# A change to a kernel

A Trainium2 kernel in Tile for eight cores. Each change is traced through the code before it is run; then its result is given, and at the end why.

## The inputs

From the reference program:

~~~python
kernel_name = 'mk_recurrent_d2_jaxref_r8_a46f0c'
~~~

The reference program's inputs, by name, type and shape, before any split over the cores:

~~~text
L0_attn_hidden_states: bfloat16 [8, 512, 256]
L0_attn_Wq: bfloat16 [256, 2048]
L0_attn_Wk: bfloat16 [256, 1024]
L0_attn_Wv: bfloat16 [256, 1024]
L0_attn_Wg: bfloat16 [256, 8]
L0_attn_Wc: bfloat16 [2048, 256]
L0_attn_bc: bfloat16 [256]
L0_ffn_Wr: bfloat16 [32, 256]
L0_ffn_br: bfloat16 [32]
L0_ffn_W1: bfloat16 [32, 128, 256]
L0_ffn_W2: bfloat16 [32, 256, 128]
L0_ffn_Ws1: bfloat16 [256, 256]
L0_ffn_Ws2: bfloat16 [256, 256]
L1_attn_Wu: bfloat16 [256, 256]
L1_attn_bu: bfloat16 [256]
L1_attn_Wv: bfloat16 [256, 256]
L1_attn_bv: bfloat16 [256]
L1_attn_Wg1: bfloat16 [64, 256]
L1_attn_bg1: bfloat16 [64]
L1_attn_Wg2: bfloat16 [256, 64]
L1_attn_bg2: bfloat16 [256]
L1_attn_conv_w: bfloat16 [256, 1, 3]
L1_attn_conv_b: bfloat16 [256]
L1_ffn_w_router: bfloat16 [256, 16]
L1_ffn_we1: bfloat16 [16, 256, 128]
L1_ffn_we3: bfloat16 [16, 256, 128]
L1_ffn_we2: bfloat16 [16, 128, 256]
L1_ffn_ws1: bfloat16 [256, 512]
L1_ffn_ws3: bfloat16 [256, 512]
L1_ffn_ws2: bfloat16 [512, 256]
~~~

## The kernel

This version passes the check below.

~~~python
from concourse import mybir
import concourse.bass as bass
from concourse.masks import make_identity
BF = mybir.dt.bfloat16
F32 = mybir.dt.float32
AF = mybir.ActivationFunctionType
ALU = mybir.AluOpType
AX = mybir.AxisListType
PSUM = bass.MemoryType.PSUM
DRAM = bass.MemoryType.DRAM
def input_shard_spec():
    return {"L0_attn_hidden_states": (("core_a", "core_b", "hbm"), None, None)}
def kernel(tc, ins, outs):
    nc = tc.nc
    V, S, G, T = nc.vector, nc.scalar, nc.gpsimd, nc.tensor
    out = outs[0]
    def evac(eng, dst, src):
        if eng == "V":
            V.tensor_copy(dst, src)
        else:
            S.activation(dst, src, AF.Copy)
    with (
        tc.tile_pool(name="w", bufs=1) as w,
        tc.tile_pool(name="wk", bufs=2) as wk,
        tc.tile_pool(name="dr", bufs=1, space=DRAM) as dr,
        tc.tile_pool(name="psA", bufs=2, space=PSUM) as psA,
        tc.tile_pool(name="psC", bufs=2, space=PSUM) as psC,
        tc.tile_pool(name="psD", bufs=1, space=PSUM) as psD,
    ):
        def A(name="A"):
            return psA.tile([128, 1024], F32, tag="A", name=name)
        def C(name="C"):
            return psC.tile([128, 512], F32, tag="C", name=name)
        def D(i, name="D", bf=False):
            return psD.tile([128, 1024] if bf else [128, 512], BF if bf else F32, tag="D%d" % i, name=name)
        def Cb(name="Cb"):
            return psC.tile([128, 1024], BF, tag="C", name=name)
        def W(shape, dt, name, tag=None):
            return w.tile(shape, dt, name=name, tag=tag or name)
        def load(name, shape, ap, tag=None):
            t = W(shape, BF, name, tag)
            nc.sync.dma_start(out=t[:], in_=ap)
            return t
        def load_T(name, src, rows, cols):
            t = W([128, cols // 128, rows], BF, name)
            nc.sync.dma_start_transpose(out=t[:], in_=src[:, :])
            return t
        x_in = ins["L0_attn_hidden_states"]
        xb = load("xb", [128, 4, 256], x_in.rearrange("o (a p) c -> p (o a) c", p=128))
        wg = load("wg", [128, 2, 8], ins["L0_attn_Wg"].rearrange("(k p) n -> p k n", p=128))
        wrT = load_T("wrT", ins["L0_ffn_Wr"], 32, 256)
        br = load("br", [1, 32], ins["L0_ffn_br"].rearrange("(o n) -> o n", o=1))
        wkv = W([128, 2, 2, 1024], BF, "wkv", "t_kv")
        wkk, wv = wkv[:, 0], wkv[:, 1]
        nc.sync.dma_start(out=wkk, in_=ins["L0_attn_Wk"].rearrange("(k p) n -> p k n", p=128))
        wq = load("wq", [128, 2, 2048], ins["L0_attn_Wq"].rearrange("(k p) n -> p k n", p=128), "t_q")
        nc.sync.dma_start(out=wv, in_=ins["L0_attn_Wv"].rearrange("(k p) n -> p k n", p=128))
        Ld = {}
        Ld["wuT"] = load_T("wuT", ins["L1_attn_Wu"], 256, 256)
        Ld["wvT"] = load_T("wvT", ins["L1_attn_Wv"], 256, 256)
        Ld["wg1T"] = load_T("wg1T", ins["L1_attn_Wg1"], 64, 256)
        wg2 = load("wg2", [128, 2, 64], ins["L1_attn_Wg2"].rearrange("(k p) n -> p k n", p=128))
        cwt = load("cwt", [128, 2, 3], ins["L1_attn_conv_w"].rearrange("(k p) o n -> p k (o n)", p=128))
        Ld["cb"] = load("cb", [1, 256], ins["L1_attn_conv_b"].rearrange("(o n) -> o n", o=1))
        b4 = W([128, 4, 2], BF, "b4")
        with nc.allow_non_contiguous_dma(reason="small bias loads"):
            for i, n in enumerate(("L1_attn_bu", "L1_attn_bv", "L1_attn_bg2")):
                nc.sync.dma_start(out=b4[:, i, :], in_=ins[n].rearrange("(k p) -> p k", p=128))
            nc.sync.dma_start(out=b4[0:64, 3, 0:1], in_=ins["L1_attn_bg1"].rearrange("(p o) -> p o", o=1))
        Ld["wr1"] = load("wr1", [128, 2, 16], ins["L1_ffn_w_router"].rearrange("(k p) n -> p k n", p=128))
        w1T = W([128, 2, 32, 128], BF, "w1T")
        nc.sync.dma_start_transpose(out=w1T[:].rearrange("p k e m -> p k (e m)"),
                                    in_=ins["L0_ffn_W1"].rearrange("e m d -> (e m) d"))
        w2T = W([128, 32, 256], BF, "w2T")
        nc.sync.dma_start_transpose(out=w2T[:].rearrange("p e d -> p (e d)").unsqueeze(1),
                                    in_=ins["L0_ffn_W2"].rearrange("e d m -> (e d) m"))
        wc = load("wc", [128, 16, 256], ins["L0_attn_Wc"].rearrange("(h p) n -> p h n", p=128))
        bc = load("bc", [1, 256], ins["L0_attn_bc"].rearrange("(o n) -> o n", o=1))
        ws1T = load_T("ws1T", ins["L0_ffn_Ws1"], 256, 256)
        ws2T = load_T("ws2T", ins["L0_ffn_Ws2"], 256, 256)
        ident = W([128, 128], BF, "ident")
        make_identity(nc, ident[:])
        ones1 = W([1, 128], BF, "ones1")
        V.memset(ones1[:], 1.0)
        mhalf = W([128, 4], F32, "mhalf")
        V.memset(mhalf[:], -0.5)
        v = W([128, 4, 8, 129], BF, "v", "t_v")
        V.memset(v[:, :, :, 128:129], 1.0)
        offt = W([8, 1], F32, "offt")
        OFF = 6.906768
        V.memset(offt[:], OFF)
        identf = W([8, 8], F32, "identf")
        make_identity(nc, identf[:])
        class LN:
            def __init__(self, src, a0, dst, nm):
                self.src, self.a0, self.dst = src, a0, dst
                self.st = W([128, 2, 6], F32, nm + "st")
                self.mv = W([128, 2, 2], F32, nm + "mv")
                self.rs = W([128, 2], F32, nm + "rs")
            def stats(self, i):
                V.bn_stats(self.st[:, i, :], self.src[:, self.a0 + i, :])
            def aggr(self):
                for i in range(2):
                    V.bn_aggr(self.mv[:, i, :], self.st[:, i, :])
                V.tensor_scalar(self.rs[:], self.mv[:, :, 1], 1e-5, None, op0=ALU.add)
            def rstd(self):
                G.tensor_tensor(self.rs[:], self.rs[:], mhalf[:, 0:2], op=ALU.pow)
            def norm(self):
                for i in range(2):
                    V.tensor_scalar(self.dst[:, self.a0 + i, :], self.src[:, self.a0 + i, :],
                                    self.mv[:, i, 0:1], self.rs[:, i:i + 1], op0=ALU.subtract, op1=ALU.mult)
        def tr_half(src, a0, p):
            for k in range(2):
                for i in range(2):
                    T.transpose(p[:, k * 256 + i * 128:k * 256 + (i + 1) * 128],
                                src[:, a0 + i, k * 128:(k + 1) * 128], ident[:])
        def tr_evac(eng, dst, off, p):
            evac(eng, dst[:, :, off:off + 256], p[:, 0:512].rearrange("p (k t) -> p k t", k=2))
        def flat(t):
            return t.rearrange("p a b -> p (a b)")
        xn = W([128, 4, 256], BF, "xn", "t_xn")
        xT = W([128, 2, 512], BF, "xT0")
        lns = [LN(xb, 2 * hf, xn, "n0%d" % hf) for hf in range(2)]
        for f in ("stats0", "stats1", "aggr", "rstd", "norm"):
            for ln in lns:
                if f[:-1] == "stats":
                    ln.stats(int(f[-1]))
                else:
                    getattr(ln, f)()
        for hf in range(2):
            p = Cb("xTp")
            tr_half(xn, 2 * hf, p)
            tr_evac("VA"[hf], xT, hf * 256, p)
        gam = W([8, 2, 512], F32, "gam", "sa1")
        ga, gm = gam[:, 0, :], gam[:, 1, :]
        lg = W([8, 512], F32, "lg")
        lg3 = W([96, 512], BF, "lg3")
        lm = W([8, 512], BF, "lm")
        sel = W([96, 8, 128], BF, "sel")
        ng = W([128, 4, 8], F32, "ng")
        GA = W([128, 8, 384], BF, "GA", "t_GA")
        GB = W([128, 8, 896], BF, "GB")
        blkA = ((0, 0, 256, 0), (1, 128, 256, 256))
        blkB = ((0, 256, 512, 0), (1, 256, 512, 256), (2, 256, 512, 512), (3, 384, 512, 768))
        gp = C("gp")
        for k in range(2):
            T.matmul(gp[0:8, :], wg[:, k, :], xT[:, k, :], start=k == 0, stop=k == 1)
        S.activation(ga, gp[0:8, :], AF.Abs, bias=offt[:])
        V.tensor_scalar(gm, gp[0:8, :], OFF, 0.0, op0=ALU.add, op1=ALU.min)
        S.activation(ga, ga, AF.Exp, scale=-1.0)
        S.activation(ga, ga, AF.Ln, bias=1.0)
        G.memset(lg3[:], 0.0)
        G.memset(sel[:], 0.0)
        for q in range(3):
            G.affine_select(sel[:], sel[:], pattern=[[-1, 8], [0, 128]], compare_op=ALU.not_equal, fill=1.0,
                            base=-32 * q, channel_multiplier=1)
        def fg_scan():
            V.tensor_tensor_scan(lg[:], gm, ga, 0.0, op0=ALU.add, op1=ALU.subtract)
            V.tensor_copy(lg3[0:8, :], lg[:])
            V.tensor_tensor(ga, lg[:], lg3[0:8, :], op=ALU.subtract)
            V.tensor_copy(lm[:], ga)
            V.tensor_tensor(lg3[64:72, :], ga, lm[:], op=ALU.subtract)
            V.tensor_copy(lg3[32:40, :], lm[:])
        ngp = [None]
        def fg_tr():
            ngp[0] = C("ngp")
            for j in range(4):
                T.transpose(ngp[0][:, j * 8:(j + 1) * 8], lg[:, j * 128:(j + 1) * 128], identf[:])
        def fg_ng():
            V.tensor_scalar(ng[:].rearrange("p a b -> p (a b)"), ngp[0][:, 0:32], -1.0, None, op0=ALU.mult)
        def gates(hf, h, ring):
            Gt, blk = (GA, blkA) if hf == 0 else (GB, blkB)
            p = D(ring, "lgp")
            T.matmul(p[:, 0:256], sel[:, h, :], lg3[:, hf * 256:(hf + 1) * 256], start=True, stop=True)
            for (j, t0, t1, o) in blk:
                S.activation(Gt[:, h, o:o + t1 - t0], p[:, t0 - hf * 256:t1 - hf * 256], AF.Exp,
                             bias=ng[:, j, h:h + 1])
                if t0 <= j * 128:
                    m = (j + 1) * 128 - t0
                    d = Gt[:, h, o:o + m]
                    G.affine_select(d, d, pattern=[[1, m]], compare_op=ALU.is_ge, fill=0.0,
                                    base=t0 - j * 128, channel_multiplier=-1)
        xnl = W([128, 4, 256], BF, "xnl", "t_xl")
        xn32 = W([128, 4, 256], F32, "xn32", "kc")
        xTl = W([128, 2, 512], BF, "xTl", "t_xTl")
        nb = W([128, 4], F32, "nb")
        def rt_lo(hf):
            mv, rs = lns[hf].mv, lns[hf].rs
            n = nb[:, 2 * hf:2 * hf + 2]
            V.scalar_tensor_tensor(n, mv[:, :, 0], -1.0, rs[:], op0=ALU.mult, op1=ALU.mult)
            for i in range(2):
                a = 2 * hf + i
                G.tensor_scalar(xn32[:, a, :], xb[:, a, :], rs[:, i:i + 1], nb[:, a:a + 1],
                                op0=ALU.mult, op1=ALU.add)
                G.tensor_tensor(xnl[:, a, :], xn32[:, a, :], xn[:, a, :], op=ALU.subtract)
        def rt_tr(hf):
            p = Cb("xTlp")
            tr_half(xnl, 2 * hf, p)
            tr_evac("A", xTl, hf * 256, p)
        sg = W([128, 4, 8, 4], F32, "sg")
        sgf = sg[:].rearrange("p a g e -> p (a g e)")
        def rt_mm():
            rp = C("rp")
            for a in range(4):
                o = rp[:, a * 32:(a + 1) * 32]
                for k in range(2):
                    T.matmul(o, xT[:, k, a * 128:(a + 1) * 128], wrT[:, k, :], start=k == 0, stop=False)
                    T.matmul(o, xTl[:, k, a * 128:(a + 1) * 128], wrT[:, k, :], start=False, stop=False)
                T.matmul(o, ones1[:], br[:], start=False, stop=True)
            S.activation(sgf, rp[:, 0:128], AF.Exp, scale=-1.0)
        t4 = W([128, 8, 32], F32, "t4")
        gw = W([128, 4, 8], F32, "gw")
        m8 = W([128, 4, 8], F32, "m8")
        gk = W([128, 4, 8], F32, "gk")
        ms = W([128, 4, 32], F32, "ms")
        m8b = W([128, 4, 8], F32, "m8b")
        ek = W([128, 4, 32], F32, "ek")
        rsum = W([128, 4], F32, "rsum")
        gate = W([128, 4, 32], BF, "gate")
        gT = W([32, 512], BF, "gT")
        gTd = dr.tile([32, 512], BF, name="gTd")
        def rt_1():
            V.tensor_scalar(sgf, sgf, 1.0, None, op0=ALU.add)
            V.reciprocal(sgf, sgf)
        sg3 = sg[:].rearrange("p a g e -> p (a g) e")
        def rt_2():
            a0, a1, a2, a3 = (sg3[:, :, i] for i in range(4))
            V.tensor_tensor(t4[:, 0, :], a0, a1, op=ALU.max)
            V.tensor_tensor(t4[:, 1, :], a0, a1, op=ALU.min)
            V.tensor_tensor(t4[:, 2, :], a2, a3, op=ALU.max)
            V.tensor_tensor(t4[:, 3, :], a2, a3, op=ALU.min)
            V.tensor_tensor(t4[:, 4, :], t4[:, 0, :], t4[:, 2, :], op=ALU.add)
            V.tensor_tensor(t4[:, 5, :], t4[:, 0, :], t4[:, 1, :], op=ALU.add)
            V.tensor_tensor(t4[:, 6, :], t4[:, 2, :], t4[:, 3, :], op=ALU.add)
            V.tensor_tensor(t4[:, 4, :], t4[:, 4, :], t4[:, 5, :], op=ALU.max)
            V.tensor_tensor(gw[:].rearrange("p a g -> p (a g)"), t4[:, 4, :], t4[:, 6, :], op=ALU.max)
        def rt_3():
            for a in range(4):
                V.max(m8[:, a, :], gw[:, a, :])
            V.tensor_tensor(gk[:], gw[:], m8[:, :, 3:4].to_broadcast([128, 4, 8]), op=ALU.is_ge)
            V.tensor_tensor(ms[:].rearrange("p a (g e) -> p (a g) e", e=4), sg3,
                            gk[:].rearrange("p a g -> p (a g)").unsqueeze(2).to_broadcast([128, 32, 4]), op=ALU.mult)
        def rt_4():
            for a in range(4):
                V.max(m8b[:, a, :], ms[:, a, :])
            V.tensor_tensor(ek[:], ms[:], m8b[:, :, 5:6].to_broadcast([128, 4, 32]), op=ALU.is_ge)
            V.tensor_tensor(ms[:], ms[:], ek[:], op=ALU.mult)
        def rt_5():
            V.reduce_sum(rsum[:], ms[:], axis=AX.X)
            V.tensor_scalar(rsum[:], rsum[:], 1e-20, None, op0=ALU.add)
            V.reciprocal(rsum[:], rsum[:])
            V.scalar_tensor_tensor(gate[:], ms[:], 2.5, rsum[:].unsqueeze(2).to_broadcast([128, 4, 32]),
                                   op0=ALU.mult, op1=ALU.mult)
        def load_gates(src, e, hf):
            t = wk.tile([128, 16, 256], BF, name="gb")
            nc.sync.dma_start(
                out=t[:],
                in_=src[e:e + 16, hf * 256:(hf + 1) * 256].unsqueeze(0).to_broadcast([128, 16, 256]))
            return t
        gbs = {}
        def rt_6():
            gtp = Cb("gtp")
            for a in range(4):
                T.transpose(gtp[0:32, a * 128:(a + 1) * 128], gate[:, a, :], ident[:])
            V.tensor_copy(gT[:], gtp[0:32, 0:512])
            nc.sync.dma_start(out=gTd[:], in_=gT[:])
            gbs[0, 0] = load_gates(gTd, 0, 0)
            gbs[0, 1] = load_gates(gTd, 16, 0)
        bias = W([128, 4, 2], F32, "bias")
        hb = W([128, 2], F32, "hb")
        dg = W([128, 2, 3, 128], BF, "dg")
        cwf = W([128, 2, 3], F32, "cwf")
        wg2T = W([64, 2, 128], BF, "wg2T")
        def l1_const():
            V.tensor_copy(bias[:, 0:3, :], b4[:, 0:3, :])
            V.tensor_copy(bias[0:64, 3, 0:1], b4[0:64, 3, 0:1])
            V.tensor_scalar(hb[:], bias[:, 2, :], 0.5, None, op0=ALU.mult)
            V.tensor_copy(cwf[:], cwt[:])
            for k in range(2):
                for t in range(3):
                    G.tensor_scalar(dg[:, k, t, :], ident[:], cwf[:, k, t:t + 1], 1.0, op0=ALU.mult, op1=ALU.mult)
            wtp = Cb("wtp")
            for k in range(2):
                T.transpose(wtp[0:64, k * 128:(k + 1) * 128], wg2[:, k, :], ident[:])
            V.tensor_copy(wg2T[:].rearrange("p a b -> p (a b)"), wtp[0:64, 0:256])
        kT = W([128, 8, 512], BF, "kT")
        qT = W([128, 16, 512], BF, "qT", "sh1")
        def proj(eng, dst, wt, hp):
            p = A("pj")
            for i in range(2):
                for k in range(2):
                    T.matmul(p[:, i * 512:(i + 1) * 512], wt[:, k, (2 * hp + i) * 128:(2 * hp + i + 1) * 128],
                             xT[:, k, :], start=k == 0, stop=k == 1)
            evac(eng, dst[:, 2 * hp:2 * hp + 2, :].rearrange("p a b -> p (a b)"), p[:])
        def proj_v(eng, a):
            p = A("vp")
            for i in range(2):
                for k in range(2):
                    T.matmul(p[:, i * 512:(i + 1) * 512], xT[:, k, a * 128:(a + 1) * 128],
                             wv[:, k, i * 512:(i + 1) * 512], start=k == 0, stop=k == 1)
            evac(eng, v[:, a, :, 0:128], p[:].rearrange("p (h d) -> p h d", d=128))
        def gA(h):
            return lambda: gates(0, h, h % 2)
        tiles = [(proj, kT, wkk, i) for i in range(4)] + [(proj, qT, wq, i) for i in range(8)] + \
            [(proj_v, a) for a in range(4)]
        engs = "VVAVAVAAVAAVAVAA"
        steps = {0: [lambda: rt_lo(0), lambda: rt_lo(1)], 2: [fg_scan], 4: [fg_tr, lambda: rt_tr(0)], 5: [fg_ng, lambda: rt_tr(1)],
                 6: [rt_mm, gA(0)], 7: [rt_1, gA(1)], 8: [rt_2, gA(2)], 9: [rt_3, gA(3)], 10: [rt_4, gA(4)],
                 11: [rt_5, gA(5)], 12: [rt_6, gA(6)], 13: [gA(7)], 14: [l1_const]}
        for n, (t, e) in enumerate(zip(tiles, engs)):
            t[0](e, *t[1:])
            for f in steps.get(n, ()):
                f()
        SC = 1.0 / (128.0 ** 0.5)
        yTs = {}
        def attn_S(hf, h, r):
            p = A("S")
            if hf == 0:
                a = wk.tile([128, 2, 384], BF, name="at0", tag="at", bufs=4)
                for r in range(2):
                    for (j, t0, t1, o) in blkA:
                        T.matmul(p[:, r * 512 + o:r * 512 + o + t1 - t0], kT[:, h, j * 128:(j + 1) * 128],
                                 qT[:, 2 * h + r, t0:t1], start=True, stop=True)
                S.activation(a[:], p[:].rearrange("p (r n) -> p r n", r=2)[:, :, 0:384], AF.Square, scale=SC)
                V.tensor_tensor(a[:], a[:], GA[:, h, :].unsqueeze(1).to_broadcast([128, 2, 384]), op=ALU.mult)
                return [a[:, 0, :], a[:, 1, :]]
            a = wk.tile([128, 896], BF, name="at1", tag="at", bufs=4)
            for (j, t0, t1, o) in blkB:
                T.matmul(p[:, o:o + t1 - t0], kT[:, h, j * 128:(j + 1) * 128],
                         qT[:, 2 * h + r, t0:t1], start=True, stop=True)
            S.activation(a[:], p[:, 0:896], AF.Square, scale=SC)
            V.tensor_tensor(a[:], a[:], GB[:, h, :], op=ALU.mult)
            return [a[:]]
        def attn_V(hf, h, a):
            if h == 0:
                yTs[hf] = wk.tile([128, 8, 4, 128], BF, name="yT", bufs=1)
            yT = yTs[hf]
            blk = blkA if hf == 0 else blkB
            yb = wk.tile([128, 2, 2, 128], BF, name="yb")
            rn = wk.tile([128, 2, 2], F32, name="rn")
            for i in range(2):
                it = 2 * hf + i
                p = C("y")
                for r in range(2):
                    for (j, t0, t1, o) in blk:
                        if j > it:
                            continue
                        c = o + it * 128 - t0
                        T.matmul(p[:, r * 129:(r + 1) * 129], a[r][:, c:c + 128], v[:, j, h, :],
                                 start=j == 0, stop=j == it)
                pv = p[:, 0:258].rearrange("p (c d) -> p c d", d=129)
                V.tensor_scalar(rn[:, i, :], pv[:, :, 128], 1e-6, None, op0=ALU.add)
                V.reciprocal(rn[:, i, :], rn[:, i, :])
                V.tensor_tensor(yb[:, i, :, :], pv[:, :, 0:128],
                                rn[:, i, :].unsqueeze(2).to_broadcast([128, 2, 128]), op=ALU.mult)
            nc.sync.dma_start_transpose(out=yT[:, h, :, :], in_=yb[:].rearrange("p i r d -> p (i r d)"))
        def moe0_up(hf, g):
            n = 4 if g < 8 else 2
            p = A("h")
            for i in range(n):
                for k in range(2):
                    l = w1T[:, k, 4 * g + i, :] if g < 8 else ws1T[:, k, i * 128:(i + 1) * 128]
                    T.matmul(p[:, i * 256:(i + 1) * 256], l, xT[:, k, hf * 256:(hf + 1) * 256],
                             start=k == 0, stop=k == 1)
            q = wk.tile([128, 1024], BF, name="q", bufs=4)
            r = wk.tile([128, 1024], BF, name="r", bufs=3)
            S.activation(r[:, 0:n * 256], p[:, 0:n * 256], AF.Relu)
            V.tensor_tensor(q[:, 0:n * 256], r[:, 0:n * 256], r[:, 0:n * 256], op=ALU.mult)
            if g < 8:
                o = 4 * (g % 4)
                G.tensor_tensor(q[:], q[:], gbs[hf, g // 4][:, o:o + 4, :].rearrange("p a b -> p (a b)"), op=ALU.mult)
            return q
        accs = {}
        def moe0_down(hf, g, q):
            if g == 0:
                accs[hf] = D(hf, "acc")
            acc = accs[hf]
            n = 4 if g < 8 else 2
            for i in range(n):
                for a in range(2):
                    T.matmul(acc[:, a * 256:(a + 1) * 256], q[:, i * 256 + a * 128:i * 256 + (a + 1) * 128],
                             w2T[:, 4 * g + i, :] if g < 8 else ws2T[:, i, :],
                             start=g == 0 and i == 0 and a == 0, stop=g == 8 and i == n - 1,
                             skip_group_check=True)
        x1 = W([128, 4, 256], F32, "x1")
        zT = W([128, 2, 514], BF, "zT", "t_xTl")
        xn1 = W([128, 4, 256], BF, "xn1", "t_xl")
        cTd = dr.tile([16, 512], BF, name="cTd")
        cT = W([16, 512], BF, "cT")
        go = W([128, 2, 512], BF, "go")
        kc = W([128, 2, 512], F32, "kc")
        zr = W([128, 256], F32, "zr")
        V.memset(zr[:], 0.0)
        cbs = {}
        def chain(hf):
            sl = wk.tile([128, 2, 256], F32, name="sl", tag="r", bufs=3)
            S.activation(flat(sl[:]), accs[hf][:], AF.Silu)
            yield
            p = D(hf, "wcp")
            ln = LN(x1, 2 * hf, xn1, "n1%d" % hf)
            def wc_mm(c):
                o = p[:, c * 256:(c + 1) * 256]
                T.matmul(o, ones1[:], bc[:], start=True, stop=False)
                for h in range(16):
                    T.matmul(o, yTs[hf][:, h // 2, 2 * c + h % 2, :], wc[:, h, :], start=False, stop=h == 15)
            def resid(c):
                V.tensor_tensor(sl[:, c, :], p[:, c * 256:(c + 1) * 256], sl[:, c, :], op=ALU.mult)
                V.tensor_tensor(x1[:, 2 * hf + c, :], sl[:, c, :], xb[:, 2 * hf + c, :], op=ALU.add)
                ln.stats(c)
            wc_mm(0)
            yield
            wc_mm(1)
            resid(0)
            yield
            if hf == 0:
                V.memset(zT[:, :, 0:1], 0.0)
                V.memset(zT[:, :, 513:514], 0.0)
            resid(1)
            ln.aggr()
            yield
            ln.rstd()
            yield
            ln.norm()
            yield
            p = D(hf, "xTp1", True)
            tr_half(xn1, 2 * hf, p)
            yield
            tr_evac("A", zT, 1 + hf * 256, p)
            yield
            rp = D(hf, "rp1")
            for a in range(2):
                t0 = 1 + (2 * hf + a) * 128
                for k in range(2):
                    T.matmul(rp[:, a * 16:(a + 1) * 16], zT[:, k, t0:t0 + 128], Ld["wr1"][:, k, :],
                             start=k == 0, stop=k == 1)
            yield
            def w2(nm, n=16):
                return wk.tile([128, 2, n], F32, name=nm, bufs=1)
            lo, n8, dd, mk, th = w2("lo"), w2("n8", 8), w2("dd"), w2("mk"), w2("th")
            V.tensor_copy(flat(lo[:]), rp[:, 0:32])
            for a in range(2):
                V.max(n8[:, a, :], lo[:, a, :])
            V.tensor_tensor(dd[:], lo[:], n8[:, :, 0:1].to_broadcast([128, 2, 16]), op=ALU.subtract)
            V.tensor_tensor(mk[:], lo[:], n8[:, :, 3:4].to_broadcast([128, 2, 16]), op=ALU.is_ge)
            yield
            S.activation(th[:], dd[:], AF.Tanh, scale=0.5)
            yield
            V.tensor_scalar(dd[:], th[:], -1.0, 1.0, op0=ALU.mult, op1=ALU.add)
            V.reciprocal(dd[:], dd[:])
            V.scalar_tensor_tensor(dd[:], th[:], 1.0, dd[:], op0=ALU.add, op1=ALU.mult)
            V.tensor_tensor(dd[:], dd[:], mk[:], op=ALU.mult)
            rs1 = wk.tile([128, 2], F32, name="rs1", bufs=1)
            V.reduce_sum(rs1[:], dd[:], axis=AX.X)
            V.reciprocal(rs1[:], rs1[:])
            cw = wk.tile([128, 2, 16], BF, name="cw", bufs=1)
            V.scalar_tensor_tensor(cw[:], dd[:], 0.8, rs1[:].unsqueeze(2).to_broadcast([128, 2, 16]),
                                   op0=ALU.mult, op1=ALU.mult)
            yield
            ctp = D(hf, "ctp", True)
            for a in range(2):
                T.transpose(ctp[0:16, a * 128:(a + 1) * 128], cw[:, a, :], ident[:])
            yield
            h = slice(hf * 256, (hf + 1) * 256)
            V.tensor_copy(cT[:, h], ctp[0:16, 0:256])
            nc.sync.dma_start(out=cTd[:, h], in_=cT[:, h])
            cbs[hf] = load_gates(cTd, 0, hf)
            yield
        def l1_attn(hf):
            z = zT[:, :, 1 + hf * 256:1 + (hf + 1) * 256]
            p = C("hg")
            for k in range(2):
                T.matmul(p[0:64, 0:256], Ld["wg1T"][:, k, :], z[:, k, :], start=k == 0, stop=k == 1)
            yield
            hg = wk.tile([64, 256], BF, name="hg", bufs=1)
            S.activation(hg[:], p[0:64, 0:256], AF.Relu, bias=bias[0:64, 3, 0:1])
            yield
            p = C("g2")
            for m in range(2):
                T.matmul(p[:, m * 256:(m + 1) * 256], wg2T[:, m, :], hg[:], start=True, stop=True)
            yield
            gt = wk.tile([128, 2, 256], F32, name="gt", tag="r", bufs=3)
            for m in range(2):
                S.activation(gt[:, m, :], p[:, m * 256:(m + 1) * 256], AF.Tanh, bias=hb[:, m:m + 1], scale=0.5)
            yield
            G.tensor_scalar(gt[:], gt[:], 1.0, 1.0, op0=ALU.mult, op1=ALU.add)
            ps = []
            for u, wt in enumerate((Ld["wuT"], Ld["wvT"])):
                p = C("uv")
                for m in range(2):
                    for k in range(2):
                        T.matmul(p[:, m * 256:(m + 1) * 256], wt[:, k, m * 128:(m + 1) * 128], z[:, k, :],
                                 start=k == 0, stop=k == 1)
                ps.append(p)
                yield
            uv = [wk.tile([128, 2, 256], F32, name="uv%d" % u, tag="at", bufs=4) for u in range(2)]
            for u in range(2):
                for m in range(2):
                    V.scalar_tensor_tensor(uv[u][:, m, :], ps[u][:, m * 256:(m + 1) * 256], bias[:, u, m:m + 1],
                                           gt[:, m, :], op0=ALU.add, op1=ALU.mult)
                yield
            h = slice(hf * 256, (hf + 1) * 256)
            for m in range(2):
                V.tensor_tensor_scan(kc[:, m, h], uv[0][:, m, :], zr[:],
                                     0.0 if hf == 0 else kc[:, m, 255:256], op0=ALU.add, op1=ALU.add)
            yield
            V.scalar_tensor_tensor(go[:, :, h], kc[:, :, h], 0.25, uv[1][:], op0=ALU.mult, op1=ALU.mult)
            yield
        sa1 = W([128, 4, 256], F32, "sa1")
        def l1_mix(hf):
            p = C("s1p")
            for c in range(2):
                a = 2 * hf + c
                o = p[:, c * 256:(c + 1) * 256]
                T.matmul(o, ones1[:], Ld["cb"][:], start=True, stop=False, skip_group_check=True)
                for k in range(2):
                    for t in range(3):
                        T.matmul(o[:, k * 128:(k + 1) * 128], zT[:, k, a * 128 + t:a * 128 + t + 128], dg[:, k, t, :],
                                 start=False, stop=False, skip_group_check=True)
                for k in range(2):
                    T.matmul(o, go[:, k, a * 128:(a + 1) * 128], Ld["wuT"][:, k, :], start=False, stop=k == 1,
                             skip_group_check=True)
            yield
            evac("A", flat(sa1[:, 2 * hf:2 * hf + 2, :]), p[:])
            yield
        def moe1_up(t0, n, g):
            ne = 512 // n
            z = zT[:, :, 1 + t0:1 + t0 + n]
            p = A("ab")
            sh = g * ne >= 16
            for u in range(2):
                for i in range(ne):
                    x = g * ne + i - (16 if sh else 0)
                    for k in range(2):
                        l = (Ld["s1"], Ld["s3"])[u][:, k, x * 128:(x + 1) * 128] if sh else (Ld["e1"], Ld["e3"])[u][:, x, k, :]
                        T.matmul(p[:, u * 512 + i * n:u * 512 + (i + 1) * n], l, z[:, k, :],
                                 start=k == 0, stop=k == 1)
            r = wk.tile([128, ne, n], BF, name="r1", tag="r", bufs=3)
            S.activation(flat(r[:]), p[:, 0:512], AF.Silu)
            q = wk.tile([128, 512], BF, name="q1", tag="q", bufs=4)
            if not sh:
                c = t0 % 256
                V.tensor_tensor(r[:], r[:], cbs[t0 // 256][:, ne * g:ne * (g + 1), c:c + n], op=ALU.mult)
                V.tensor_tensor(q[:], p[:, 512:1024], flat(r[:]), op=ALU.mult)
            else:
                V.scalar_tensor_tensor(q[:], p[:, 512:1024], 0.2, flat(r[:]), op0=ALU.mult, op1=ALU.mult)
            return q
        def moe1_down(t0, n, g, q):
            ne = 512 // n
            if g == 0:
                accs["l1", t0] = D(1 if t0 == 256 else 0, "bcc")
            acc = accs["l1", t0]
            for i in range(ne):
                x = g * ne + i
                for a in range(n // 128):
                    o = i * n + a * 128
                    T.matmul(acc[:, a * 256:(a + 1) * 256], q[:, o:o + 128],
                             Ld["e2"][:, x, :] if x < 16 else Ld["s2"][:, x - 16, :],
                             start=x == 0 and a == 0, stop=x == 19, skip_group_check=True)
        def l1_tail(t0, n):
            acc = accs["l1", t0]
            a0, na = t0 // 128, n // 128
            sl = wk.tile([128, 2, 256], F32, name="sl", tag="r", bufs=3)
            mine = wk.tile([128, 512], BF, name="mine", tag="yb")
            for c in range(na):
                S.activation(sl[:, c, :], acc[:, c * 256:(c + 1) * 256], AF.Silu)
                V.tensor_tensor(sl[:, c, :], sl[:, c, :], sa1[:, a0 + c, :], op=ALU.mult)
                V.tensor_tensor(mine[:, c * 256:(c + 1) * 256], sl[:, c, :], x1[:, a0 + c, :], op=ALU.add)
            ev = Ld["every"][:, a0 * 2048:(a0 + na) * 2048].rearrange("p (r f) -> p r f", r=8)
            with tc.collective(replica_groups=[list(range(8))], shared_outs=[ev], sems=1) as cc:
                (recv,) = cc.sems
                inc = cc.remote_dma_broadcast_einops(ev, mine[:, 0:na * 256], remote_sem=recv, repeat="R p f -> S p R f")
                cc.wait_inc(recv, inc, acquire=[ev])
            for c in range(na):
                a = a0 + c
                nc.sync.dma_start(out=out[:, a * 128:(a + 1) * 128, :].rearrange("r p c -> p r c"),
                                  in_=ev.rearrange("p r (a c) -> p r a c", a=na)[:, :, c, :])
        def load_e13():
            e1 = W([128, 16, 2, 128], BF, "e1", "t_q")
            e3 = W([128, 16, 2, 128], BF, "e3", "t_kv")
            for t, n in ((e1, "L1_ffn_we1"), (e3, "L1_ffn_we3")):
                for k in range(2):
                    nc.sync.dma_start(out=t[:, :, k, :], in_=ins[n][:, k * 128:(k + 1) * 128, :].rearrange("e p h -> p e h"))
            Ld["e1"], Ld["e3"] = e1, e3
        def load_e2():
            Ld["e2"] = W([128, 16, 256], BF, "e2", "t_GA")
            nc.sync.dma_start(out=Ld["e2"][:], in_=ins["L1_ffn_we2"].rearrange("e p d -> p e d"))
        def load_ss():
            ss = W([128, 3, 1024], BF, "ss", "t_v")
            Ld["s1"] = ss[:, 0, :].rearrange("p (k n) -> p k n", k=2)
            Ld["s3"] = ss[:, 1, :].rearrange("p (k n) -> p k n", k=2)
            Ld["s2"] = ss[:, 2, :].rearrange("p (k n) -> p k n", k=4)
            for i, k in ((1, 2), (3, 2), (2, 4)):
                nc.sync.dma_start(out=Ld["s%d" % i], in_=ins["L1_ffn_ws%d" % i].rearrange("(k p) n -> p k n", p=128))
            Ld["every"] = W([128, 8192], BF, "every", "sh1")
        def gb_load(hf, i):
            gbs[hf, i] = load_gates(gTd, 16 * i, hf)
        items = [("0", hf, g) for hf in range(2) for g in range(9)]
        items += [("1", 0, 256, g) for g in range(10)]
        items += [("1", 256, 128, g) for g in range(5)] + [("1", 384, 128, g) for g in range(5)]
        N = len(items)
        at, qs = {}, {}
        live = []
        def pump():
            if live:
                try:
                    next(live[0])
                except StopIteration:
                    live.pop(0)
                    pump()
        def values(n):
            if 0 <= n < N and items[n][0] == "0" and items[n][2] < 8:
                attn_V(items[n][1], items[n][2], at.pop(n))
        def down(n):
            if 0 <= n < N:
                it = items[n]
                if it[0] == "0":
                    moe0_down(it[1], it[2], qs.pop(n))
                else:
                    moe1_down(it[1], it[2], it[3], qs.pop(n))
        for n in range(N + 2):
            it = items[n] if n < N else None
            if n == 0:
                load_e13()
            if n == 5:
                gb_load(1, 0)
            if n == 9:
                gb_load(1, 1)
                load_e2()
            if n == 18:
                load_ss()
            if it is None:
                pump()
                values(n - 1)
                down(n - 2)
            elif it[0] == "0":
                _, hf, g = it
                if g < 8:
                    at[n] = attn_S(hf, g, 0)
                    if hf == 0:
                        gates(1, g, 1)
                qs[n] = moe0_up(hf, g)
                pump()
                values(n - 1)
                pump()
                if g < 8 and hf == 1:
                    at[n] += attn_S(hf, g, 1)
                pump()
                down(n - 2)
            else:
                qs[n] = moe1_up(it[1], it[2], it[3])
                pump()
                down(n - 2)
                pump()
            if n == 10:
                live.append(chain(0))
            if n == 17:
                live.append(l1_attn(0))
            if n == 19:
                live.insert(0, chain(1))
            if n == 24:
                live.append(l1_attn(1))
                live.append(l1_mix(0))
                live.append(l1_mix(1))
            if n == 29:
                while live:
                    pump()
                l1_tail(0, 256)
            if n == 34:
                l1_tail(256, 128)
        l1_tail(384, 128)
~~~

## The check

Each version is built for the chip and then run in the instruction-level simulator with its race detector on. The run must end, and the outputs must be finite and agree with the reference within bounds. A version can fail by a data race, a semaphore race, a deadlock, NaN or inf, wrong values, a read of memory that it has not written, or a refusal by the build. The simulator fills memory that was never written with NaN and refuses most reads of bytes that still belong to an earlier tile. Tile gives a tile its slot at its first write; tiles of one tag take their slots in the order in which the code first writes them, while other ready work may be reordered; a deadlock over slots is found when the kernel is built.

## Change 1, to the kernel above

~~~diff
--- before.py
+++ after.py
@@ -1,3 +1,4 @@
+import contextlib
 from concourse import mybir
 import concourse.bass as bass
 from concourse.masks import make_identity
@@ -55,19 +56,6 @@
         nc.sync.dma_start(out=wkk, in_=ins["L0_attn_Wk"].rearrange("(k p) n -> p k n", p=128))
         wq = load("wq", [128, 2, 2048], ins["L0_attn_Wq"].rearrange("(k p) n -> p k n", p=128), "t_q")
         nc.sync.dma_start(out=wv, in_=ins["L0_attn_Wv"].rearrange("(k p) n -> p k n", p=128))
-        Ld = {}
-        Ld["wuT"] = load_T("wuT", ins["L1_attn_Wu"], 256, 256)
-        Ld["wvT"] = load_T("wvT", ins["L1_attn_Wv"], 256, 256)
-        Ld["wg1T"] = load_T("wg1T", ins["L1_attn_Wg1"], 64, 256)
-        wg2 = load("wg2", [128, 2, 64], ins["L1_attn_Wg2"].rearrange("(k p) n -> p k n", p=128))
-        cwt = load("cwt", [128, 2, 3], ins["L1_attn_conv_w"].rearrange("(k p) o n -> p k (o n)", p=128))
-        Ld["cb"] = load("cb", [1, 256], ins["L1_attn_conv_b"].rearrange("(o n) -> o n", o=1))
-        b4 = W([128, 4, 2], BF, "b4")
-        with nc.allow_non_contiguous_dma(reason="small bias loads"):
-            for i, n in enumerate(("L1_attn_bu", "L1_attn_bv", "L1_attn_bg2")):
-                nc.sync.dma_start(out=b4[:, i, :], in_=ins[n].rearrange("(k p) -> p k", p=128))
-            nc.sync.dma_start(out=b4[0:64, 3, 0:1], in_=ins["L1_attn_bg1"].rearrange("(p o) -> p o", o=1))
-        Ld["wr1"] = load("wr1", [128, 2, 16], ins["L1_ffn_w_router"].rearrange("(k p) n -> p k n", p=128))
         w1T = W([128, 2, 32, 128], BF, "w1T")
         nc.sync.dma_start_transpose(out=w1T[:].rearrange("p k e m -> p k (e m)"),
                                     in_=ins["L0_ffn_W1"].rearrange("e m d -> (e m) d"))
@@ -78,6 +66,19 @@
         bc = load("bc", [1, 256], ins["L0_attn_bc"].rearrange("(o n) -> o n", o=1))
         ws1T = load_T("ws1T", ins["L0_ffn_Ws1"], 256, 256)
         ws2T = load_T("ws2T", ins["L0_ffn_Ws2"], 256, 256)
+        Ld = {}
+        Ld["wuT"] = load_T("wuT", ins["L1_attn_Wu"], 256, 256)
+        Ld["wvT"] = load_T("wvT", ins["L1_attn_Wv"], 256, 256)
+        Ld["wg1T"] = load_T("wg1T", ins["L1_attn_Wg1"], 64, 256)
+        wg2 = load("wg2", [128, 2, 64], ins["L1_attn_Wg2"].rearrange("(k p) n -> p k n", p=128))
+        cwt = load("cwt", [128, 2, 3], ins["L1_attn_conv_w"].rearrange("(k p) o n -> p k (o n)", p=128))
+        b4 = W([128, 5, 2], BF, "b4")
+        with nc.allow_non_contiguous_dma(reason="small bias loads"):
+            for i, n in enumerate(("L1_attn_bu", "L1_attn_bv", "L1_attn_bg2")):
+                nc.sync.dma_start(out=b4[:, i, :], in_=ins[n].rearrange("(k p) -> p k", p=128))
+            nc.sync.dma_start(out=b4[:, 4, :], in_=ins["L1_attn_conv_b"].rearrange("(k p) -> p k", p=128))
+            nc.sync.dma_start(out=b4[0:64, 3, 0:1], in_=ins["L1_attn_bg1"].rearrange("(p o) -> p o", o=1))
+        Ld["wr1"] = load("wr1", [128, 2, 16], ins["L1_ffn_w_router"].rearrange("(k p) n -> p k n", p=128))
         ident = W([128, 128], BF, "ident")
         make_identity(nc, ident[:])
         ones1 = W([1, 128], BF, "ones1")
@@ -91,6 +92,15 @@
         V.memset(offt[:], OFF)
         identf = W([8, 8], F32, "identf")
         make_identity(nc, identf[:])
+        sel = W([64, 8, 128], BF, "sel")
+        G.memset(sel[:], 0.0)
+        for q in range(2):
+            G.affine_select(sel[:], sel[:], pattern=[[-1, 8], [0, 128]], compare_op=ALU.not_equal, fill=1.0,
+                            base=-32 * q, channel_multiplier=1)
+        zr = W([128, 256], F32, "zr")
+        V.memset(zr[:], 0.0)
+        warm = W([128, 512], BF, "warm", "t_q")
+        V.memset(warm[:], 0.0)
         class LN:
             def __init__(self, src, a0, dst, nm):
                 self.src, self.a0, self.dst = src, a0, dst
@@ -118,6 +128,12 @@
             evac(eng, dst[:, :, off:off + 256], p[:, 0:512].rearrange("p (k t) -> p k t", k=2))
         def flat(t):
             return t.rearrange("p a b -> p (a b)")
+        manual = contextlib.ExitStack()
+        manual.enter_context(tc.manual_schedule(engines={
+            mybir.EngineType.PE, mybir.EngineType.Activation, mybir.EngineType.DVE, mybir.EngineType.Pool}))
+        wp = D(0, "warmp")
+        for i in range(13):
+            T.matmul(wp[:], warm[:, 0:128], warm[:], start=True, stop=True)
         xn = W([128, 4, 256], BF, "xn", "t_xn")
         xT = W([128, 2, 512], BF, "xT0")
         lns = [LN(xb, 2 * hf, xn, "n0%d" % hf) for hf in range(2)]
@@ -134,9 +150,7 @@
         gam = W([8, 2, 512], F32, "gam", "sa1")
         ga, gm = gam[:, 0, :], gam[:, 1, :]
         lg = W([8, 512], F32, "lg")
-        lg3 = W([96, 512], BF, "lg3")
-        lm = W([8, 512], BF, "lm")
-        sel = W([96, 8, 128], BF, "sel")
+        lg3 = W([64, 512], BF, "lg3")
         ng = W([128, 4, 8], F32, "ng")
         GA = W([128, 8, 384], BF, "GA", "t_GA")
         GB = W([128, 8, 896], BF, "GB")
@@ -150,17 +164,10 @@
         S.activation(ga, ga, AF.Exp, scale=-1.0)
         S.activation(ga, ga, AF.Ln, bias=1.0)
         G.memset(lg3[:], 0.0)
-        G.memset(sel[:], 0.0)
-        for q in range(3):
-            G.affine_select(sel[:], sel[:], pattern=[[-1, 8], [0, 128]], compare_op=ALU.not_equal, fill=1.0,
-                            base=-32 * q, channel_multiplier=1)
         def fg_scan():
             V.tensor_tensor_scan(lg[:], gm, ga, 0.0, op0=ALU.add, op1=ALU.subtract)
             V.tensor_copy(lg3[0:8, :], lg[:])
-            V.tensor_tensor(ga, lg[:], lg3[0:8, :], op=ALU.subtract)
-            V.tensor_copy(lm[:], ga)
-            V.tensor_tensor(lg3[64:72, :], ga, lm[:], op=ALU.subtract)
-            V.tensor_copy(lg3[32:40, :], lm[:])
+            V.tensor_tensor(lg3[32:40, :], lg[:], lg3[0:8, :], op=ALU.subtract)
         ngp = [None]
         def fg_tr():
             ngp[0] = C("ngp")
@@ -208,7 +215,7 @@
                     T.matmul(o, xTl[:, k, a * 128:(a + 1) * 128], wrT[:, k, :], start=False, stop=False)
                 T.matmul(o, ones1[:], br[:], start=False, stop=True)
             S.activation(sgf, rp[:, 0:128], AF.Exp, scale=-1.0)
-        t4 = W([128, 8, 32], F32, "t4")
+        t4 = W([128, 32, 6], F32, "t4")
         gw = W([128, 4, 8], F32, "gw")
         m8 = W([128, 4, 8], F32, "m8")
         gk = W([128, 4, 8], F32, "gk")
@@ -224,16 +231,10 @@
             V.reciprocal(sgf, sgf)
         sg3 = sg[:].rearrange("p a g e -> p (a g) e")
         def rt_2():
-            a0, a1, a2, a3 = (sg3[:, :, i] for i in range(4))
-            V.tensor_tensor(t4[:, 0, :], a0, a1, op=ALU.max)
-            V.tensor_tensor(t4[:, 1, :], a0, a1, op=ALU.min)
-            V.tensor_tensor(t4[:, 2, :], a2, a3, op=ALU.max)
-            V.tensor_tensor(t4[:, 3, :], a2, a3, op=ALU.min)
-            V.tensor_tensor(t4[:, 4, :], t4[:, 0, :], t4[:, 2, :], op=ALU.add)
-            V.tensor_tensor(t4[:, 5, :], t4[:, 0, :], t4[:, 1, :], op=ALU.add)
-            V.tensor_tensor(t4[:, 6, :], t4[:, 2, :], t4[:, 3, :], op=ALU.add)
-            V.tensor_tensor(t4[:, 4, :], t4[:, 4, :], t4[:, 5, :], op=ALU.max)
-            V.tensor_tensor(gw[:].rearrange("p a g -> p (a g)"), t4[:, 4, :], t4[:, 6, :], op=ALU.max)
+            V.tensor_tensor(t4[:, :, 0:3], sg3[:, :, 0:3], sg3[:, :, 1:4], op=ALU.add)
+            V.tensor_tensor(t4[:, :, 3:5], sg3[:, :, 0:2], sg3[:, :, 2:4], op=ALU.add)
+            V.tensor_tensor(t4[:, :, 5:6], sg3[:, :, 0:1], sg3[:, :, 3:4], op=ALU.add)
+            V.reduce_max(gw[:].rearrange("p a g -> p (a g)"), t4[:], axis=AX.X)
         def rt_3():
             for a in range(4):
                 V.max(m8[:, a, :], gw[:, a, :])
@@ -266,19 +267,16 @@
             nc.sync.dma_start(out=gTd[:], in_=gT[:])
             gbs[0, 0] = load_gates(gTd, 0, 0)
             gbs[0, 1] = load_gates(gTd, 16, 0)
-        bias = W([128, 4, 2], F32, "bias")
+        bias = W([128, 5, 2], F32, "bias")
         hb = W([128, 2], F32, "hb")
-        dg = W([128, 2, 3, 128], BF, "dg")
         cwf = W([128, 2, 3], F32, "cwf")
         wg2T = W([64, 2, 128], BF, "wg2T")
         def l1_const():
             V.tensor_copy(bias[:, 0:3, :], b4[:, 0:3, :])
+            V.tensor_copy(bias[:, 4, :], b4[:, 4, :])
             V.tensor_copy(bias[0:64, 3, 0:1], b4[0:64, 3, 0:1])
             V.tensor_scalar(hb[:], bias[:, 2, :], 0.5, None, op0=ALU.mult)
             V.tensor_copy(cwf[:], cwt[:])
-            for k in range(2):
-                for t in range(3):
-                    G.tensor_scalar(dg[:, k, t, :], ident[:], cwf[:, k, t:t + 1], 1.0, op0=ALU.mult, op1=ALU.mult)
             wtp = Cb("wtp")
             for k in range(2):
                 T.transpose(wtp[0:64, k * 128:(k + 1) * 128], wg2[:, k, :], ident[:])
@@ -301,16 +299,19 @@
             evac(eng, v[:, a, :, 0:128], p[:].rearrange("p (h d) -> p h d", d=128))
         def gA(h):
             return lambda: gates(0, h, h % 2)
+        rt_lo(0)
+        rt_lo(1)
         tiles = [(proj, kT, wkk, i) for i in range(4)] + [(proj, qT, wq, i) for i in range(8)] + \
             [(proj_v, a) for a in range(4)]
-        engs = "VVAVAVAAVAAVAVAA"
-        steps = {0: [lambda: rt_lo(0), lambda: rt_lo(1)], 2: [fg_scan], 4: [fg_tr, lambda: rt_tr(0)], 5: [fg_ng, lambda: rt_tr(1)],
-                 6: [rt_mm, gA(0)], 7: [rt_1, gA(1)], 8: [rt_2, gA(2)], 9: [rt_3, gA(3)], 10: [rt_4, gA(4)],
-                 11: [rt_5, gA(5)], 12: [rt_6, gA(6)], 13: [gA(7)], 14: [l1_const]}
+        engs = "VVAVAVAVAVAVAVAV"
+        steps = {3: [fg_scan], 4: [fg_tr, lambda: rt_tr(0), lambda: rt_tr(1)],
+                 5: [fg_ng, rt_mm, gA(0)], 6: [rt_1], 7: [rt_2, gA(1)], 8: [gA(2)], 9: [rt_3, gA(3)], 10: [gA(4)],
+                 11: [rt_4, gA(5)], 12: [rt_5], 13: [rt_6, gA(6)], 15: [gA(7)]}
         for n, (t, e) in enumerate(zip(tiles, engs)):
             t[0](e, *t[1:])
             for f in steps.get(n, ()):
                 f()
+        manual.close()
         SC = 1.0 / (128.0 ** 0.5)
         yTs = {}
         def attn_S(hf, h, r):
@@ -336,7 +337,7 @@
                 yTs[hf] = wk.tile([128, 8, 4, 128], BF, name="yT", bufs=1)
             yT = yTs[hf]
             blk = blkA if hf == 0 else blkB
-            yb = wk.tile([128, 2, 2, 128], BF, name="yb")
+            yb = wk.tile([128, 2, 2, 128], BF, name="yb", bufs=4)
             rn = wk.tile([128, 2, 2], F32, name="rn")
             for i in range(2):
                 it = 2 * hf + i
@@ -364,7 +365,10 @@
                              start=k == 0, stop=k == 1)
             q = wk.tile([128, 1024], BF, name="q", bufs=4)
             r = wk.tile([128, 1024], BF, name="r", bufs=3)
-            S.activation(r[:, 0:n * 256], p[:, 0:n * 256], AF.Relu)
+            if hf == 0 and g % 2:
+                V.tensor_scalar(r[:, 0:n * 256], p[:, 0:n * 256], 0.0, None, op0=ALU.max)
+            else:
+                S.activation(r[:, 0:n * 256], p[:, 0:n * 256], AF.Relu)
             V.tensor_tensor(q[:, 0:n * 256], r[:, 0:n * 256], r[:, 0:n * 256], op=ALU.mult)
             if g < 8:
                 o = 4 * (g % 4)
@@ -389,8 +393,6 @@
         cT = W([16, 512], BF, "cT")
         go = W([128, 2, 512], BF, "go")
         kc = W([128, 2, 512], F32, "kc")
-        zr = W([128, 256], F32, "zr")
-        V.memset(zr[:], 0.0)
         cbs = {}
         def chain(hf):
             sl = wk.tile([128, 2, 256], F32, name="sl", tag="r", bufs=3)
@@ -507,18 +509,26 @@
             yield
         sa1 = W([128, 4, 256], F32, "sa1")
         def l1_mix(hf):
+            cv = wk.tile([128, 2, 256], BF, name="cv", bufs=1)
+            tp = wk.tile([128, 2, 256], F32, name="cvt", bufs=1)
+            for k in range(2):
+                zs = [zT[:, k, hf * 256 + t:hf * 256 + t + 256] for t in range(3)]
+                ws = [cwf[:, k, t:t + 1] for t in range(3)]
+                G.tensor_scalar(tp[:, 0, :], zs[0], ws[0], bias[:, 4, k:k + 1], op0=ALU.mult, op1=ALU.add)
+                G.tensor_scalar(tp[:, 1, :], zs[1], ws[1], 1.0, op0=ALU.mult, op1=ALU.mult)
+                G.tensor_tensor(tp[:, 0, :], tp[:, 0, :], tp[:, 1, :], op=ALU.add)
+                G.tensor_scalar(tp[:, 1, :], zs[2], ws[2], 1.0, op0=ALU.mult, op1=ALU.mult)
+                G.tensor_tensor(cv[:, k, :], tp[:, 0, :], tp[:, 1, :], op=ALU.add)
+                yield
             p = C("s1p")
             for c in range(2):
-                a = 2 * hf + c
                 o = p[:, c * 256:(c + 1) * 256]
-                T.matmul(o, ones1[:], Ld["cb"][:], start=True, stop=False, skip_group_check=True)
-                for k in range(2):
-                    for t in range(3):
-                        T.matmul(o[:, k * 128:(k + 1) * 128], zT[:, k, a * 128 + t:a * 128 + t + 128], dg[:, k, t, :],
-                                 start=False, stop=False, skip_group_check=True)
-                for k in range(2):
-                    T.matmul(o, go[:, k, a * 128:(a + 1) * 128], Ld["wuT"][:, k, :], start=False, stop=k == 1,
-                             skip_group_check=True)
+                for k in range(2):
+                    T.matmul(o, go[:, k, (2 * hf + c) * 128:(2 * hf + c + 1) * 128], Ld["wuT"][:, k, :],
+                             start=k == 0, stop=False, skip_group_check=True)
+                for k in range(2):
+                    T.matmul(o[:, k * 128:(k + 1) * 128], cv[:, k, c * 128:(c + 1) * 128], ident[:],
+                             start=False, stop=k == 1, skip_group_check=True)
             yield
             evac("A", flat(sa1[:, 2 * hf:2 * hf + 2, :]), p[:])
             yield
@@ -560,7 +570,7 @@
             acc = accs["l1", t0]
             a0, na = t0 // 128, n // 128
             sl = wk.tile([128, 2, 256], F32, name="sl", tag="r", bufs=3)
-            mine = wk.tile([128, 512], BF, name="mine", tag="yb")
+            mine = wk.tile([128, 512], BF, name="mine", tag="yb", bufs=4)
             for c in range(na):
                 S.activation(sl[:, c, :], acc[:, c * 256:(c + 1) * 256], AF.Silu)
                 V.tensor_tensor(sl[:, c, :], sl[:, c, :], sa1[:, a0 + c, :], op=ALU.mult)
@@ -574,13 +584,15 @@
                 a = a0 + c
                 nc.sync.dma_start(out=out[:, a * 128:(a + 1) * 128, :].rearrange("r p c -> p r c"),
                                   in_=ev.rearrange("p r (a c) -> p r a c", a=na)[:, :, c, :])
-        def load_e13():
-            e1 = W([128, 16, 2, 128], BF, "e1", "t_q")
-            e3 = W([128, 16, 2, 128], BF, "e3", "t_kv")
-            for t, n in ((e1, "L1_ffn_we1"), (e3, "L1_ffn_we3")):
-                for k in range(2):
-                    nc.sync.dma_start(out=t[:, :, k, :], in_=ins[n][:, k * 128:(k + 1) * 128, :].rearrange("e p h -> p e h"))
-            Ld["e1"], Ld["e3"] = e1, e3
+        def load_e13(i):
+            if i == 0:
+                Ld["e1"] = W([128, 16, 2, 128], BF, "e1", "t_q")
+                Ld["e3"] = W([128, 16, 2, 128], BF, "e3", "t_kv")
+            for m in ("e1", "e3"):
+                src = ins["L1_ffn_w" + m]
+                for k in range(2):
+                    nc.sync.dma_start(out=Ld[m][:, 4 * i:4 * i + 4, k, :],
+                                      in_=src[4 * i:4 * i + 4, k * 128:(k + 1) * 128, :].rearrange("e p h -> p e h"))
         def load_e2():
             Ld["e2"] = W([128, 16, 256], BF, "e2", "t_GA")
             nc.sync.dma_start(out=Ld["e2"][:], in_=ins["L1_ffn_we2"].rearrange("e p d -> p e d"))
@@ -619,8 +631,10 @@
                     moe1_down(it[1], it[2], it[3], qs.pop(n))
         for n in range(N + 2):
             it = items[n] if n < N else None
-            if n == 0:
-                load_e13()
+            if n in (3, 5, 7, 9):
+                load_e13((n - 3) // 2)
+            if n == 1:
+                l1_const()
             if n == 5:
                 gb_load(1, 0)
             if n == 9:
@@ -658,13 +672,14 @@
             if n == 19:
                 live.insert(0, chain(1))
             if n == 24:
-                live.append(l1_attn(1))
-                live.append(l1_mix(0))
-                live.append(l1_mix(1))
+                mix0 = l1_mix(0)
+                live += [mix0, l1_attn(1), l1_mix(1)]
             if n == 29:
-                while live:
+                while mix0 in live:
                     pump()
                 l1_tail(0, 256)
             if n == 34:
+                while live:
+                    pump()
                 l1_tail(256, 128)
         l1_tail(384, 128)
~~~

### Trace

1. The diff, in order.
 - An import of `contextlib`.
 - The L1 loads move after `ws2T`; `cb` goes, `b4` grows to `[128, 5, 2]`, and row 4 takes `conv_b`.
 - `sel` (now 64 rows) and `zr` are built early.
 - `warm`, `[128, 512]` bf16, tag `t_q`, is new, with a DVE memset.
 - `tc.manual_schedule` is entered for PE, Activation, DVE and Pool; 13 matmuls go into `wp`, tag `D0`.
 - `lg3` has 64 rows; `lm` goes; the split has two terms.
 - `t4` is `[128, 32, 6]`; `rt_2` is four instructions.
 - `bias` has 5 rows; `dg` goes.
 - `rt_lo` runs before the tile loop; `engs` and `steps` change; `manual.close()` follows.
 - `yb` and `mine` get `bufs=4`; the relu for odd g of half 0 is on DVE.
 - `l1_mix` computes the convolution on Pool into `cv`, `cvt`.
 - `load_e13` is cut in four, at n = 3, 5, 7, 9; `l1_const` moves to n = 1.
 - `live` is reordered, with `mix0` awaited at n = 29 and the rest at n = 34.

2. The moved L1 loads. `b4[:, 4, :]` is filled by a DMA from `conv_b` viewed `(k p) -> p k`, so `b4[p, 4, k]` is the bias of channel k*128 + p. `l1_const` copies rows 0 to 2, row 4 and part of row 3. The unwritten part of row 3 is not read. `Ld["cb"]` has no reader left, since `l1_mix` dropped it. Clean.

3. `sel` and `lg3`. The loop over q = 0, 1 puts ones at partitions h and 32 + h. `lg3` is zeroed on all 64 rows by `G.memset`, then rows 0:8 get bf16 of `lg` and rows 32:40 get the remainder. Is the cross-quadrant output a trouble? Both inputs, `lg[:]` and `lg3[0:8, :]`, start at partition 0; only the output starts at 32, and the Trainium skill's Vector page ties its hang to two SBUF inputs in different quadrants. The K extent is 64 in both matmul operands. Two bf16 terms keep roughly 16 bits of `lg`, a precision loss that is small beside bf16 gates unless `lg` is large.

4. `rt_2`. Of four values, the six pair sums are 3 neighbours (0+1, 1+2, 2+3), 2 at distance two (0+2, 1+3) and 0+3. Columns 0:3, 3:5 and 5:6 fill all six of `t4`, and the max over the last axis is the sum of the two largest. Shapes are `[128, 32, 3]`, `[128, 32, 2]` and `[128, 32, 1]`; the output is `[128, 32]`. Equal to the old formula.

5. `warm` and its tag. The pool `w` has `bufs=1`, so tag `t_q` has one slot. Who writes it first? `wq = load("wq", [128, 2, 2048], ..., "t_q")` issues its DMA among the first loads, long before `V.memset(warm[:], 0.0)`. Tiles of one tag are first written in code order, so `wq` takes the slot and `warm` comes second. `warm` can take it only when `wq` is released, and a release depends on every access of the tile.

6. Which accesses of `wq` remain? The tile list has `[(proj, qT, wq, i) for i in range(8)]`, positions n = 4 to 11. Each does `T.matmul(p[...], wt[:, k, ...], xT[:, k, :], ...)` with `wt = wq`. The last reader is at n = 11. So the memset of `warm` must follow the PE matmuls of position 11.

7. Could the memset simply run late? The readers of `warm` are the first PE instructions inside the manual region:
 `for i in range(13): T.matmul(wp[:], warm[:, 0:128], warm[:], start=True, stop=True)`.
 The region names `mybir.EngineType.PE`, so PE keeps the written order: 13 warm matmuls, the `tr_half` transposes of `xn`, the `gp` matmuls, then proj at n = 0, 1, ..., 11. The 13 warm matmuls need the memset. The memset needs the slot. The slot needs the proj matmuls at n = 4 to 11. Those stand behind the warm matmuls on PE. The ring is closed: matmul 0 of `wp` ← memset of `warm` ← release of `wq` ← proj n = 11 ← matmul 0 of `wp`.

8. Does any line break the ring? A different slot would: `bufs=1` for `w`, and `W` passes `tag` straight to `w.tile` with no override of `bufs`. An earlier first write of `warm` would: the `wq` DMA is above in the code. A reordering on PE would: outside a manual region PE could take the proj matmuls ahead, since they depend on `xT` and `wq` only; inside it that freedom is what the call takes away. The printed code does not show the body of `manual_schedule`, but its name and its engine set leave order fixing as its evident effect. DVE may add a second hold, a guess: the memset is written before the region, ahead of the LN `stats` that produce `xn` for `xT`. Nothing breaks the ring.

9. The old kernel shared `t_q` between `wq` and `e1`, where `e1` was written at n = 0 of the items loop, after all proj. That order has no ring; `warm` inserted between them has.

10. The rest, briefly. `l1_mix(0)` reads `zT` columns up to 257, one of half 1, written by `tr_evac` in `chain(1)`; `chain(1)` is inserted at the front of `live` at n = 19 and drains first, so the write precedes. The three taps are columns hf*256 + t, matching `a*128 + t` before. `tp` and `cv` are SBUF operands on Pool, with no PSUM. In `l1_mix` the start flag falls on k = 0 of each `c`; the second clears bits of the bank, but column half 0 is finished by then, so nothing adds onto it later. `cv` as stationary operand with `ident` moving gives the transpose of `cv`, as needed.

11. `load_e13` at n = 3 to 9 writes `e1` and `e3` by fours: 0:4 up to 12:16, all 16 experts, before moe1 at n = 18. `l1_const` at n = 1 precedes `l1_attn` and the use of `hb`, `wg2T`. At n = 34, `sa1` for half 1 is written by the drain before `l1_tail(256, 128)`. The DVE relu reads `p` once from PSUM. `yb` and `mine` agree on `bufs=4`.

12. Weighing. The numeric changes close, and the remaining risk there is the two-term `lg` split. The slot ring on `t_q` does not depend on timing: the warm matmuls stand ahead of the last reader of the tile whose slot they need. A slot deadlock is found when the kernel is built, before any simulated value. The forecast is a deadlock.

Verdict before the run: it deadlocks (chance of passing: 5 in 100).

### Result

The version deadlocked.

~~~text
concourse.bass_interp.DeadlockException: Deadlock detected!
Tile warm_182 (needed by I-183, InstMemset from kernel.py::103) is waiting for a slot of tag 't_q' of pool 'w' (bufs=1); all of that tag's slots are held by wq_121.
Tile e3_655 (needed by I-658, InstDMACopy from kernel.py::594) is waiting for a slot of tag 't_kv' of pool 'w' (bufs=1); all of that tag's slots are held by wkv_119.
Tile ss_1598 (needed by I-1599, InstDMACopy from kernel.py::605) is waiting for a slot of tag 't_v' of pool 'w' (bufs=1); all of that tag's slots are held by v_163.
If the tiles on a line above must be live at the same time, raise bufs= for their tag or give some of them another tag.
Core 0, ins I-187, InstMatmult from kernel.py::136 deadlocked waiting for instruction I-183, InstMemset from kernel.py::103 to complete in instruction I-187
Core 0, ins I-188, InstMatmult from kernel.py::136 deadlocked waiting for instruction I-183, InstMemset from kernel.py::103 to complete in instruction I-188
Core 0, ins I-188, InstMatmult from kernel.py::136 deadlocked waiting for instruction I-187, InstMatmult from kernel.py::136 to start in instruction I-188
Core 0, ins I-189, InstMatmult from kernel.py::136 deadlocked waiting for instruction I-188, InstMatmult from kernel.py::136 to start in instruction I-189
Core 0, ins I-192, InstMatmult from kernel.py::136 deadlocked waiting for instruction I-183, InstMemset from kernels/t
~~~

## Trying a fix

Steps 5 to 8 found this ring. `warm_182`, needed by memset I-183, waits for the `t_q` slot held by `wq_121`; matmuls I-187 and I-188 wait for I-183. A repair can use a slot first used after the warm matmuls; tag `t_GA` has one, at no extra space.

~~~diff
--- before.py
+++ after.py
@@ -100,5 +100,5 @@
         zr = W([128, 256], F32, "zr")
         V.memset(zr[:], 0.0)
-        warm = W([128, 512], BF, "warm", "t_q")
+        warm = W([128, 512], BF, "warm", "t_GA")
         V.memset(warm[:], 0.0)
         class LN:
~~~

`warm` is the first tile written under `t_GA`; `GA` follows once the 13 matmuls, already ahead on PE, are done, and `e2` follows `GA`. The slot is 6144 bytes per partition for `GA` and 8192 for `e2`, so 1024 fit. `wq` then reaches its readers, and the waits of `e3_655` and `ss_1598` should clear. What remains is a fault hidden until now, such as the two-term `lg` split, judged unlikely. Chance of passing: 86 in 100.

The patched version passed the check.

The run confirms that the slot ring was what stopped the version: with `warm` under `t_GA`, both other waits clear too. The patched version was not run on a chip. The patch cures the fault and keeps the whole change; it gives up no overlap the code shows, since the first `gates` matmul already follows the warm ones on PE. Tag `sh1`, first used by `qT`, would serve as well.

## Why change 1 failed

The slot of a tag with `bufs=1` is held until its tile's last access, so a later tile of the tag must not feed anything that an engine's fixed order puts ahead of that access. The rule is in the code and the message. Before the change no tile stood between `wq` and `e1` on `t_q`, and `e1` was first written after every `proj` call.

On a chip. The build stops while the instructions are being ordered, so no program exists and nothing reaches a chip.

The trace in hindsight. The forecast was right. Steps 5 to 7 decided it.

Step 8 is false in "they depend on `xT` and `wq` only": each `proj` also takes a slot by `p = A("pj")`. The ring does not rest on it.

Step 8 leaned on the unseen body of `manual_schedule` for PE order. The line with I-188 waiting for I-187 to start fits that order but does not prove it, since both matmuls write `wp`; the deadlock fits it too. Its "second hold" on DVE is a guess that no printed line of the message shows; if it is real, it keeps `xn` and so `xT` back and closes the same slot ring without PE order. The patch removes both forms. The precision of the two-term `lg` split (step 3) was open here; the patched version keeps it and passes the check.

To carry over. When a new tile must wait for an old tile's slot, check that no access of the old tile waits, through data or through an engine's order, for the new tile's first write. Where an engine's order is fixed by hand, start by comparing the new tile's first reader with the old tile's last reader on that engine.
